# A change to a kernel

A Trainium2 kernel in raw Bass. Each change is traced through the code before it is run; then its result is given, and at the end why.

## The inputs

The reference program's inputs, by name, type and shape:

~~~text
x: float32 [128, 64, 128]
ctx_1024: float32 [128, 64, 128]
L0_xattn_w: float32 [1, 1, 128]
L0_xattn_u: float32 [1, 1, 128]
L0_ffn_Ws1: float32 [128, 512]
L0_ffn_bs1: float32 [512]
L0_ffn_Ws2: float32 [256, 128]
L0_ffn_bs2: float32 [128]
L0_ffn_We1: float32 [12, 128, 768]
L0_ffn_be1: float32 [12, 768]
L0_ffn_We2: float32 [12, 384, 128]
L0_ffn_be2: float32 [12, 128]
L0_ffn_Wr: float32 [128, 12]
L0_ffn_br: float32 [12]
~~~

## The kernel

This version passes the check below. Parts that the changes do not touch are left out, as marked.

~~~python
from contextlib import ExitStack
import concourse.bass as bass
from concourse import mybir
ALU = mybir.AluOpType
ACT = mybir.ActivationFunctionType
AX = mybir.AxisListType
F32 = mybir.dt.float32
F16 = mybir.dt.float16
BF16 = mybir.dt.bfloat16
I32 = mybir.dt.int32
U32 = mybir.dt.uint32
PE = mybir.EngineType.PE
P = 128
# ... lines 14 to 17 left out
def xattn_ffn_kernel(nc, x, ctx_in, w, u, Ws1, bs1, Ws2, bs2, We1, be1, We2, be2, Wr, br, out):
    BATCH, T_LEN, C = x.shape
    E = Wr.shape[1]
    N = BATCH * T_LEN
    G = 1024
    J = G // P
    H = G // 2
    JH = H // P
    NG = N // G
# ... lines 27 to 29 left out
    S = 256
    NT = 2 * N // S + E - 1
    CAP = N + S
    ROW = P + 2
    W = 5
    PADROW = E * CAP
    NOWHERE = 1 << 20
    assert C == P and KR == 3 and KS == 2 and NG % 2 == 0 and E == 12 and H % T_LEN == 0
# ... lines 38 to 40 left out
    sorted_d = nc.dram_tensor("sorted_rows", (E * CAP + S, ROW), F32, kind="Internal").ap()
    parts_d = nc.dram_tensor("bias_parts", (3, (E + 1) * C), BF16, kind="Internal").ap()
    y_d = nc.dram_tensor("expert_out", (2 * N, P), F32, kind="Internal").ap()
    yg_d = y_d.rearrange("(g j p k) c -> g p j (k c)", j=J, p=P, k=2)
    with ExitStack() as ctx:
        def sb(name, shape, dt):
            return ctx.enter_context(nc.sbuf_tensor(name, shape, dt))
        def ps(name, shape, dt):
            return ctx.enter_context(nc.psum_tensor(name, shape, dt))
        def sem(name):
            return ctx.enter_context(nc.semaphore(name))
        acc = sb("acc", [P, NG * J, C], F32)
        w1h = sb("w1h", [P, E * 2 * HR], F16)
        w1l = sb("w1l", [P, E * 2 * HR], F16)
        w2 = sb("w2", [P, E * KR, C], F32)
# ... lines 56 to 58 left out
        s2 = sb("s2", [P, KS, C], F32)
# ... lines 60 to 68 left out
        b2s = sb("b2s", [3, (E + 1) * C], BF16)
        ewu = sb("ewu", [P, 2], F32)
        decay = sb("decay", [P, 2 * H + 1], F32)
        identf = sb("identf", [P, P], F32)
        identh = sb("identh", [P, P], F16)
        diagu = sb("diagu", [P, P], F32)
        before = sb("before", [P, P], BF16)
        ones = sb("ones", [P, P], BF16)
        epsc = sb("epsc", [P, 1], F32)
        scale1 = sb("scale1", [P, NG * J], F32)
        bias1 = sb("bias1", [P, NG * J], F32)
        eidx = sb("eidx", [P, E], F32)
        ebase = sb("ebase", [P, E], F32)
        hist = sb("hist", [P, E], BF16)
# ... lines 83 to 92 stand in the diff
        ct = sb("ct", [P, 2, J, C], F32)
        ek = sb("ek", [P, 2, 2, 2, H], F32)
        fw = sb("fw", [P, 2, 2 * H + 1], F32)
        bw = sb("bw", [P, 2, 2 * H + 1], F32)
        nsig = sb("nsig", [P, 2, J, C], F32)
# ... lines 98 to 108 left out
        xn = sb("xn", [P, J, C], F32)
        rows = sb("rows", [P, 2, J, 2, ROW], F32)
# ... lines 111 to 126 left out
        b2f = hidw[0:E + 1, 0:C]
        b2r = hidw[0:E + 1, C:2 * C]
        b2t = hidw[0:E + 1, 2 * C:4 * C].bitcast(BF16)[:, 0:3 * C].rearrange("p (m c) -> p m c", m=3)
        NF = NG // 2 * J
        xnw = xn[:, :, :].rearrange("p j c -> p (j c)")
        first = [xnw[:, b * 16 * NF:(b + 1) * 16 * NF] for b in range(2)]
# ... lines 133 to 141 stand in the diff
        fww = fw[:, :, :].rearrange("p a n -> p (a n)")
        tgl = fww[:, 0:KR * S].rearrange("p (k n) -> p k n", k=KR)
        nsigw = nsig[:, :, :, :].rearrange("p a j c -> p (a j c)")
        tyo = nsigw[:, 0:W * S].rearrange("p (s h c) -> p s h c", s=W, h=2)
        ekw = ek[:, :, :, :, :].rearrange("p a h v n -> p (a h v n)")
        thid = ekw[:, 0:W * KR * S].rearrange("p (s k n) -> p s k n", s=W, k=KR)
# ... lines 148 to 152 left out
        p_rt = ps("p_rt", [P, 512], F32)
        p_g = ps("p_g", [P, H], F32)
        p_a = ps("p_a", [P, H], F32)
        p_y = ps("p_y", [P, H], F32)
        p_lg = p_rt[:, 0:J * E]
# ... lines 158 to 163 stand in the diff
        p_ty = p_y
        passed = sem("passed")
        x_in = [sem(f"x_in{b}") for b in range(2)]
        first_bn = sem("first_bn")
        first_mv = sem("first_mv")
# ... lines 169 to 176 left out
        parts_in = sem("parts_in")
# ... lines 178 to 218 left out
        gl_done = sem("gl_done")
        hid_done = sem("hid_done")
        yp_done = sem("yp_done")
        acc_done = sem("acc_done")
        whi_done = sem("whi_done")
# ... lines 224 to 229 stand in the diff
        t_out = [sem(f"t_out{k}") for k in range(W)]
        txp_done = sem("txp_done")
        tx_done = sem("tx_done")
        tg_done = sem("tg_done")
        ta_done = sem("ta_done")
# ... lines 235 to 242 left out
        SW_LOADS, POOL_CONSTS, DVE_CONSTS, META, TABS = 16 * 10, 18, 11, 3, 4
        LNS = 7
        def grp(i, c):
            return 2 * i + c
        def turn(i, c):
            return i + c // 2 + 1
        def steps(eng, body):
# ... lines 250 to 252 left out
            with eng.Fori(2, NG // 2) as i:
                body(i, 0)
                body(i, 1)
            body(NG // 2, 0)
            body(NG // 2, 1)
            body(NG // 2 + 1, 0)
# ... lines 259 to 266 stand in the diff
        def ifat(eng, i, c, back, sm, value):
            if not isinstance(i, int) or grp(i, c) >= back:
                eng.wait_ge(sm, value)
        def alone(eng):
            eng.sem_inc(passed, 1)
        with nc.Block() as block:
            @block.sync
            def _(sp):
                def loads(i, c):
                    if not stages(i, c)[0]:
# ... lines 277 to 295 left out
                def body(i, c):
                    loads(i, c)
                    if isinstance(i, int) and grp(i, c) in (0, 1):
                        for g in range(grp(i, c) * NG // 2, (grp(i, c) + 1) * NG // 2):
                            sp.dma_start(acc[:, g * J:(g + 1) * J, :], xg_d[g, :, :, :]).then_inc(x_in[grp(i, c)], 16)
                    weights(i, c)
                    if isinstance(i, int) and grp(i, c) == 1:
                        sp.wait_ge(dve_const, DVE_CONSTS)
                        sp.dma_start(parts_d.rearrange("m (e c) -> e m c", c=C), b2t[:, :, :]).then_inc(parts_out, 16)
                        sp.wait_ge(pool_const, POOL_CONSTS)
                        sp.dma_start(sorted_d[PADROW:PADROW + S, :].rearrange("(h p) r -> p h r", p=P),
                                     pad[:, :, :]).then_inc(pad_out, 16)
                        sp.wait_ge(parts_out, 16)
                        sp.dma_start(b2s[:, :], parts_d).then_inc(parts_in, 16)
                    if isinstance(i, int) and grp(i, c) == 2:
# ... lines 311 to 319 stand in the diff
                sp.wait_ge(w2_in, 16)
                for k in range(2):
                    sp.wait_ge(scat[k], 16 * 2 * J * (NG // 2))
            @block.gpsimd
            def _(pool):
                n = [0]
                def const(ins):
                    n[0] += 1
                    ins.then_inc(pool_const, 1)
                def behind(ins):
                    pool.wait_ge(pool_const, n[0])
                    const(ins())
                const(nc.gpsimd.memset(identf[:, :], 0.0))
                behind(lambda: nc.gpsimd.affine_select(out=identf[:, :], in_=identf[:, :], compare_op=ALU.not_equal,
                                                       fill=1.0, base=0, pattern=[[-1, P]], channel_multiplier=1))
                const(nc.gpsimd.memset(identh[:, :], 0.0))
                behind(lambda: nc.gpsimd.affine_select(out=identh[:, :], in_=identh[:, :], compare_op=ALU.not_equal,
                                                       fill=1.0, base=0, pattern=[[-1, P]], channel_multiplier=1))
                const(nc.gpsimd.memset(ones[:, :], 1.0))
                const(nc.gpsimd.memset(before[:, :], 1.0))
                behind(lambda: nc.gpsimd.affine_select(out=before[:, :], in_=before[:, :], compare_op=ALU.is_ge,
                                                       fill=0.0, base=-1, pattern=[[1, P]], channel_multiplier=-1))
                const(nc.gpsimd.memset(epsc[:, :], EPS))
                const(nc.gpsimd.memset(hist[:, :], 0.0))
                const(nc.gpsimd.iota(eidx[:, :], pattern=[[1, E]], base=0, channel_multiplier=0,
                                     allow_small_or_imprecise_dtypes=True))
                const(nc.gpsimd.iota(ebase[:, :], pattern=[[CAP, E]], base=0, channel_multiplier=0,
# ... lines 347 to 353 stand in the diff
                for h in range(2):
                    const(nc.gpsimd.memset(fw[:, h, 0:1], 0.0))
                const(nc.gpsimd.memset(bw[:, :, 2 * H:2 * H + 1], 0.0))
                assert n[0] == POOL_CONSTS
                def chain(sm, base, stat, guessed, v, m, r, guess, scale, bias, sign, free):
                    def small(n, out, in0, in1):
                        if not (isinstance(base, int) and base == 0 and n == 0):
                            pool.wait_ge(sm, base + n)
                            alone(pool)
                        if isinstance(in1, tuple):
                            ins = nc.gpsimd.tensor_scalar(out, in0, in1[0], in1[1], *in1[2:])
                        else:
                            ins = nc.gpsimd.tensor_tensor(out, in0, in1, ALU.mult)
                        ins.then_inc(sm, 1)
                    small(0, v, stat[:, :, 1], (EPS, None, ALU.add))
                    small(1, m, stat[:, :, 0], (-1.0, None, ALU.mult))
# ... lines 370 to 372 left out
                    small(4, r, r, (-0.5 * sign, 1.5 * sign, ALU.mult, ALU.add))
# ... lines 374 to 376 left out
                def firstnorm(b):
# ... lines 378 to 382 left out
                    of = slice(b * NF, (b + 1) * NF)
                    chain(first_step, LNS * b, mv1[b], guessed, lnv1[b], lnm1[b], lnr1[b], lng1[b],
                          scale1[:, of], bias1[:, of], -1.0, lambda: None)
                def secondnorm(i, c):
# ... lines 387 to 392 left out
                    def free():
                        if not isinstance(i, int) or g >= 1:
# ... lines 395 to 398 left out
                def low(i, c):
# ... lines 400 to 402 left out
                    nc.gpsimd.tensor_tensor(rows[:, k, :, 0, C // 2:C].bitcast(F16), xn[:, :, :],
                                            rows[:, k, :, 0, 0:C // 2].bitcast(F16), ALU.subtract).then_inc(lo_done, 1)
                def dispatch(i, c):
# ... lines 406 to 410 left out
                    pool.wait_ge(rows_done, g + 1)
                    alone(pool)
                    for j in range(J):
                        for m in range(2):
                            pool.indirect_dma_start(
# ... lines 416 to 422 stand in the diff
                        low(i, c - 2)
                    if end:
                        secondnorm(i, c - 1)
                    if ffn:
                        dispatch(i, c - 3)
                steps(pool, body)
            @block.scalar
            def _(act):
# ... lines 431 to 443 left out
                def reciprocal(i, c, h):
                    n = 2 * grp(i, c) + h
                    act.wait_ge(den_done, n + 1)
                    if not (isinstance(i, int) and n == 0):
# ... lines 448 to 457 left out
                def gelu(i, c, h, f):
                    n = 4 * grp(i, c) + 2 * h + f
                    act.wait_ge(upg_done, n + 1)
                    if not (isinstance(i, int) and n <= 1):
# ... lines 462 to 486 left out
                def sigmoids(i, c):
                    k, g = c % 2, grp(i, c)
                    if isinstance(i, int) and g % (NG // 2) == 0:
                        act.wait_ge(first_step, LNS * (g // (NG // 2) + 1))
                    ifat(act, i, c, 2, den_done, 2 * (g - 2) + 2)
                    alone(act)
                    for j in range(J):
                        ins = nc.scalar.activation(nsig[:, k, j, :], acc[:, g * J + j, :], ACT.Exp,
                                                   scale=scale1[:, bass.ds(g * J + j, 1)],
                                                   bias=bias1[:, bass.ds(g * J + j, 1)])
                    ins.then_inc(nsig_done, 1)
                def normed(i, c):
                    k, g = c % 2, grp(i, c)
                    act.wait_ge(ln_step, LNS * (g + 1))
                    if isinstance(i, int) and g == 0:
# ... lines 502 to 508 left out
                def high(i, c):
                    k, g = c % 2, grp(i, c)
                    act.wait_ge(xn_done, g + 1)
                    ifat(act, i, c, 2, xTp_done, 2 * (g - 2) + 2)
                    ifat(act, i, c, 2, scat[k], 16 * 2 * J * (turn(i, c) - 1))
                    alone(act)
# ... lines 515 to 521 stand in the diff
                        exps(i, c, 0)
                    if ffn:
                        outx(i, c - 3, 0)
                        outx(i, c - 3, 1)
                    if begin:
                        exps(i, c, 1)
                    if isinstance(i, int) and grp(i, c) in (0, 1):
                        firstguess(grp(i, c))
                    if begin:
                        sigmoids(i, c)
                    if norm:
                        normed(i, c - 2)
                    if begin:
                        reciprocal(i, c, 0)
                    if norm:
                        high(i, c - 2)
                    if end:
                        guess(i, c - 1)
                    if ffn:
# ... lines 541 to 546 left out
                        if end or norm:
# ... lines 548 to 551 left out
            def _(dve):
                n = [0]
                def const(ins, wait=True):
                    n[0] += 1
                    ins.then_inc(dve_const, 1)
                    if wait:
                        dve.wait_ge(dve_const, n[0])
# ... lines 559 to 561 left out
                const(nc.vector.tensor_copy(decay[:, :], ewu[:, 0:1].to_broadcast([P, 2 * H + 1])))
                const(nc.vector.memset(decay[:, 0:2 * H + 1:T_LEN], 0.0), False)
                const(nc.vector.tensor_scalar(diagu[:, :], identf[:, :], ewu[:, 1:2], None, ALU.mult), False)
                const(nc.vector.tensor_scalar(vup[:, :], vcol[:, :], UP, None, ALU.mult), False)
                const(nc.vector.scalar_tensor_tensor(s1l[:, :], s1f[:, :], UP, s1h[:, :], ALU.mult, ALU.subtract), False)
                const(nc.vector.scalar_tensor_tensor(wrl[:, :], wrf[:, :], UP, wrh[:, :], ALU.mult, ALU.subtract), False)
                const(nc.vector.tensor_scalar(b2r[:, :], b2f[:, :], UP, None, ALU.mult))
                const(nc.vector.tensor_copy(b2t[:, 0, :], b2r[:, :]))
                const(nc.vector.tensor_tensor(b2f[:, :], b2r[:, :], b2t[:, 0, :], ALU.subtract))
# ... lines 571 to 576 stand in the diff
                    nc.vector.tensor_tensor(ek[:, c % 2, h, 0, :], ek[:, c % 2, h, 1, :], p_ct[:, :],
                                            ALU.mult).then_inc(ekv_done, 1)
                def scan(i, c, h):
                    g = grp(i, c)
                    dve.wait_ge(ekv_done, 2 * g + h + 1)
                    ifat(dve, i, c, 1, np_done, 2 * (g - 1) + h + 1)
                    src = ek[:, c % 2, h, :, :].rearrange("p v n -> p (v n)")
                    nc.vector.tensor_tensor_scan(fw[:, h, 1:2 * H + 1], decay[:, 0:2 * H], src, 0.0,
                                                 ALU.mult, ALU.add).then_inc(swept, 1)
                    nc.vector.tensor_tensor_scan(back(bw[:, h, 0:2 * H]), back(decay[:, 1:2 * H + 1]), back(src), 0.0,
                                                 ALU.mult, ALU.add).then_inc(swept, 1)
                    dve.wait_ge(swept, 4 * g + 2 * h + 2)
                    nc.vector.memset(fw[:, h, T_LEN:2 * H + 1:T_LEN], 0.0)
                    nc.vector.memset(bw[:, h, 0:2 * H:T_LEN], 0.0).then_inc(scan_done, 1)
                def back(a):
                    p, (_, m) = a.ap[0], a.ap[-1]
                    return bass.AP(a.tensor, a.offset + m - 1, [list(p), [-1, m]])
                def den(i, c, h):
# ... lines 595 to 597 left out
                    if not (isinstance(i, int) and g == 0 and h == 0):
                        dve.wait_ge(x2_done, 2 * g + h)
                    nc.vector.scalar_tensor_tensor(dens[:, :], nsig[:, k, h * JH:(h + 1) * JH, :].rearrange("p j c -> p (j c)"),
                                                   1.0, p_den[:, :], ALU.add, ALU.mult).then_inc(den_done, 1)
                def add(i, c, h):
# ... lines 603 to 606 left out
                    nc.vector.tensor_tensor(dens[:, :], dens[:, :], rcp[:, :], ALU.mult).then_inc(newton, 1)
                    nc.vector.tensor_tensor(rcp[:, :], p_num[:, :], rcp[:, :], ALU.mult).then_inc(quo_done, 1)
                    dve.wait_ge(quo_done, n + 1)
                    nc.vector.scalar_tensor_tensor(rcp[:, :], dens[:, :], 2.0, rcp[:, :], ALU.subtract, ALU.mult).then_inc(newton, 1)
                    dve.wait_ge(newton, 2 * n + 2)
                    at = acc[:, bass.ds(g * J + h * JH, JH), :].rearrange("p j c -> p (j c)")
                    nc.vector.tensor_tensor(at, at, rcp[:, :], ALU.subtract).then_inc(x2_done, 1)
                def geglu(i, c, h, f):
# ... lines 615 to 619 left out
                    if isinstance(i, int) and n == 0:
                        dve.wait_ge(parts_out, 16)
                    nc.vector.scalar_tensor_tensor(hid[:, h, f, :], p_a[:, :], vup[:, E * 2 * KR + f:E * 2 * KR + f + 1],
                                                   gl[:, f, :], ALU.add, ALU.mult).then_inc(hid_done, 1)
                def addffn(i, c, h):
                    g = grp(i, c)
                    dve.wait_ge(yp_done, 2 * g + h + 1)
                    at = acc[:, bass.ds(g * J + h * JH, JH), :].rearrange("p j c -> p (j c)")
                    nc.vector.scalar_tensor_tensor(at, p_y[:, :], DOWN, at, ALU.mult, ALU.add).then_inc(acc_done, 1)
                def route(i, c):
# ... lines 630 to 632 left out
                    ifat(dve, i, c, 1, tab_step, TABS * g)
                    ifat(dve, i, c, 1, meta_done, META * g)
                    nc.vector.scalar_tensor_tensor(lg[:, :, :], p_lg.rearrange("p (j e) -> p j e", e=E), DOWN,
                                                   brb[:, None, :].to_broadcast([P, J, E]), ALU.mult, ALU.add).then_inc(rt_step, 1)
# ... lines 637 to 646 left out
                    nc.vector.tensor_tensor(diff[:, :], top[:, :, 0], top[:, :, 1], ALU.subtract).then_inc(diff_done, 1)
                    ins.then_inc(rt_step, 1)
                    dve.wait_ge(rt_step, 5 * g + 3)
                    nc.vector.tensor_tensor(oneh[:, :, :, :], topi[:, :, 0:2, None].to_broadcast([P, J, 2, E]),
                                            eidx[:, None, None, :].to_broadcast([P, J, 2, E]),
                                            ALU.is_equal).then_inc(rt_step, 1)
                    dve.wait_ge(rt_step, 5 * g + 4)
                    ifat(dve, i, c, 1, pf_done, g)
                    nc.vector.tensor_tensor(both[:, :, :], oneh[:, :, 0, :], oneh[:, :, 1, :], ALU.add).then_inc(both_done, 1)
                def assign(i, c):
                    k, g = c % 2, grp(i, c)
                    meta = rows[:, k, :, :, :]
                    dve.wait_ge(pf_done, g + 1)
                    nc.vector.tensor_tensor(place[:, :, :], p_pf.rearrange("p (j e) -> p j e", e=E),
                                            ebase[:, None, :].to_broadcast([P, J, E]), ALU.add).then_inc(rt_step, 1)
                    nc.vector.tensor_reduce(seen[:, :], both[:, :, :].rearrange("p j e -> p e j"), AX.X, ALU.add).then_inc(tab_step, 1)
                    nc.vector.tensor_copy(meta[:, :, :, P + 1].bitcast(I32), dest[:, :, :]).then_inc(meta_done, 1)
                    dve.wait_ge(rt_step, 5 * g + 5)
                    nc.vector.tensor_tensor(placed[:, :, :, :], oneh[:, :, :, :],
                                            place[:, :, None, :].to_broadcast([P, J, 2, E]), ALU.mult).then_inc(tab_step, 1)
                    dve.wait_ge(tab_step, TABS * g + 1)
                    nc.vector.tensor_tensor(hist[:, :], hist[:, :], seen[:, :], ALU.add).then_inc(tab_step, 1)
                    dve.wait_ge(meta_done, META * g + 1)
                    nc.vector.tensor_scalar(dest[:, :, :], dest[:, :, :], 2.0 * G, None, ALU.add).then_inc(tab_step, 1)
                    dve.wait_ge(tab_step, TABS * g + 2)
                    with nc.allow_low_precision(reason="a row's number, a whole number below 2**24"):
                        nc.vector.tensor_reduce(slot[:, k, :, :], placed[:, :, :, :], AX.X, ALU.add).then_inc(slot_done, 1)
                def weigh(i, c):
                    k, g = c % 2, grp(i, c)
                    meta = rows[:, k, :, :, :]
                    dve.wait_ge(tdiff_done, g + 1)
                    nc.vector.tensor_scalar(meta[:, :, 0, P], tdiff[:, :], DOWN / 2, DOWN / 2, ALU.mult, ALU.add).then_inc(meta_done, 1)
                    nc.vector.tensor_scalar(meta[:, :, 1, P], tdiff[:, :], -DOWN / 2, DOWN / 2, ALU.mult, ALU.add).then_inc(meta_done, 1)
                def firststats(b):
                    dve.wait_ge(x_in[b], 16 * (NG // 2))
                    alone(dve)
                    for t in range(NF):
                        ins = nc.vector.bn_stats(bns1[b][:, t, :], acc[:, b * NF + t, :])
# ... lines 685 to 687 left out
                    for t in range(NF):
# ... lines 689 to 704 left out
                def weights(i, c):
                    for e in experts(i, c):
                        dve.wait_ge(whi_done, e + 1)
                        nc.vector.scalar_tensor_tensor(w1l[:, e * 2 * HR:(e + 1) * 2 * HR], wst[:, e % 2, :], UP,
                                                       w1h[:, e * 2 * HR:(e + 1) * 2 * HR],
                                                       ALU.mult, ALU.subtract).then_inc(wlo_done, 1)
                def second(i, c):
                    k, g = c % 2, grp(i, c)
# ... lines 713 to 730 stand in the diff
                        den(i, c, 0)
                    if end:
# ... lines 733 to 790 stand in the diff
                pe.wait_ge(pool_const, POOL_CONSTS)
                nc.tensor.transpose(p_vec, vrow[:, :], identf[0:NB, 0:NB]).then_inc(pe_const, 1)
                pe.wait_ge(act_const, 4)
                pe.wait_ge(dve_const, DVE_CONSTS)
                def ctxT(i, c, h):
# ... lines 796 to 798 left out
                    if not (isinstance(i, int) and g == 0 and h == 0):
# ... lines 800 to 802 left out
                    for j in range(JH):
                        ins = nc.tensor.transpose(p_ct[:, j * P:(j + 1) * P], ct[:, k, h * JH + j, :], identf[:, :])
                    ins.then_inc(ctxT_done, 1)
                def sums(i, c, h, v):
# ... lines 807 to 810 left out
                    if not (isinstance(i, int) and n == 0):
                        pe.wait_ge(used, n)
                    for j in range(JH):
                        to = bank[:, j * P:(j + 1) * P]
                        a = v * H + j * P
                        nc.tensor.matmul(to, fw[:, h, a:a + P], identf[:, :], start=True, stop=False)
                        nc.tensor.matmul(to, bw[:, h, a + 1:a + 1 + P], identf[:, :], start=False, stop=False)
# ... lines 818 to 820 left out
                def turnx(i, c, h):
                    k, g = c % 2, grp(i, c)
                    pe.wait_ge(lo_done, g + 1)
                    if not (isinstance(i, int) and g == 0 and h == 0):
                        pe.wait_ge(xT_done, 2 * g + h)
                    for l in range(2):
                        for j in range(JH):
                            ins = nc.tensor.transpose(
                                p_xT[:, l, j * P:(j + 1) * P],
                                rows[:, k, h * JH + j, 0, l * (C // 2):(l + 1) * (C // 2)].bitcast(F16), identh[:, :])
# ... lines 831 to 843 left out
                def prefix(i, c):
# ... lines 845 to 848 left out
                    for j in range(J - 1):
                        nc.tensor.matmul(p_pf[:, (j + 1) * E:J * E], ones[:, :],
                                         both[:, j:j + 1, :].to_broadcast([P, J - 1 - j, E]), start=False, stop=False)
                    nc.tensor.matmul(p_pf, ones[:, :], hist[:, None, :].to_broadcast([P, J, E]),
# ... lines 853 to 858 left out
                def upg(i, c, h, f):
# ... lines 860 to 862 left out
                    if f == 1 and h == 0:
                        pe.wait_ge(ekv_done, min(2 * (g + 3) + 2, 2 * NG) if isinstance(i, int) else 2 * (g + 3) + 2)
                    if not (isinstance(i, int) and n <= 1):
                        pe.wait_ge(gl_done, n - 1)
                    up((p_g, p_ct)[f], HS, i, c, h, f).then_inc(upg_done, 1)
                def upa(i, c, h, f):
                    g = grp(i, c)
                    n = 4 * g + 2 * h + f
                    pe.wait_ge(xT_done, 2 * g + h + 1)
                    if not (isinstance(i, int) and n == 0):
                        pe.wait_ge(hid_done, n)
                    up(p_a, 0, i, c, h, f).then_inc(upa_done, 1)
# ... lines 875 to 884 stand in the diff
                            nc.tensor.matmul(to, hid[:, h, f, j * P:(j + 1) * P], s2[:, f, :], start=(f == 0), stop=False)
# ... lines 886 to 901 stand in the diff
                    if ffn:
                        prefix(i, c - 3)
# ... lines 904 to 909 stand in the diff
                    if ffn:
                        upa(i, c - 3, 0, 1)
# ... lines 912 to 923 stand in the diff
                if not first:
                    which[-1] = fetch(table[0:1, bass.ds(W * i - 1, 1)])[0] if kind == PE else None
                for c in range(W):
                    body(i, c, which, first, last)
            def fetch(values):
                return nc.values_load_multi_w_load_instructions(values, engines=[kind], min_val=low, max_val=high,
                    skip_runtime_bounds_check_because='the table is made of numbers in this range')[1]
            round_of(0, True, False)
            with eng.Fori(1, NT // W - 1) as i:
                round_of(i, False, False)
            round_of(NT // W - 1, False, True)
        assert NT % W == 0
        with nc.Block() as block:
            @block.sync
            def _(sp):
                def body(i, c, row, first, last):
                    if not first:
                        sp.wait_ge(t_out[c], 32 * i)
                    sp.dma_start(tin[:, c, :, :], sorted_d[bass.ds(row[c], S), :].rearrange("(h p) r -> p h r", p=P)
                                 ).then_inc(t_in[c], 16)
                tiles(sp, mybir.EngineType.SP, tileR, 0, PADROW, body)
            @block.tensor
            def _(pe):
                def turnx(i, c):
                    t = W * i + c
                    pe.wait_ge(t_in[c % W], 16 * (i + c // W + 1))
                    if not (isinstance(i, int) and t == 0):
                        pe.wait_ge(tx_done, t)
                    for l in range(2):
                        for h in range(2):
                            ins = nc.tensor.transpose(p_tx[:, 0, l * S + h * P:l * S + (h + 1) * P],
                                                      tin[:, c % W, h, l * (C // 2):(l + 1) * (C // 2)].bitcast(F16),
                                                      identh[:, :])
                    ins.then_inc(txp_done, 1)
                def up(i, c, k, e, first):
# ... lines 959 to 961 left out
                    if not (first and c == 0):
                        pe.wait_ge(thid_done, KR * (t - 1) + k + 1)
                    xh, xl = txT[:, c, 0, :], txT[:, c, 1, :]
                    for bank, off, done in ((p_tg[k], KR + k, tg_done), (p_ta[k], k, ta_done)):
                        to = bank[:, 0:S]
                        cols = bass.ds(e * (2 * HR) + off * P, P)
# ... lines 968 to 970 left out
                def down(i, c, e):
                    t = W * i + c
                    pe.wait_ge(thid_done, KR * t + KR)
                    if not (isinstance(i, int) and t == 0):
                        pe.wait_ge(ty_done, t)
                    for h in range(2):
                        to = p_ty[:, h * P:(h + 1) * P]
                        for k in range(KR):
                            nc.tensor.matmul(to, thid[:, c % W, k, h * P:(h + 1) * P],
                                             w2[:, bass.ds(e * KR + k, 1), :], start=(k == 0), stop=False)
                        ins = nc.tensor.matmul(to, ones[0:3, :], b2s[:, bass.ds(e * C, C)], start=False, stop=True)
                    ins.then_inc(typ_done, 1)
                def body(i, c, expert, first, last):
                    if first and c == 0:
# ... lines 985 to 987 left out
                    up(i, c, 0, e, first)
                    up(i, c, 1, e, first)
                    if not (first and c == 0):
                        down(i, c - 1, expert[c - 1])
                    if not (last and c + 2 >= W):
                        turnx(i, c + 2)
                    up(i, c, 2, e, first)
                    if last and c == W - 1:
                        down(i, c, e)
                tiles(pe, PE, tileE, 0, E - 1, body)
            @block.scalar
            def _(act):
                def outx(i, c, first):
                    t = W * i + c
                    act.wait_ge(txp_done, t + 1)
                    if not (first and c < W):
                        act.wait_ge(ta_done, KR * (t - W) + KR)
                    nc.scalar.activation(txT[:, c % W, :, :], p_tx[:, 0, 0:2 * S].rearrange("p (l n) -> p l n", l=2),
                                         ACT.Copy).then_inc(tx_done, 1)
                def body(i, c, expert, first, last):
                    t, e = W * i + c, expert[c]
                    if first and c == 0:
                        outx(i, 0, first)
                        outx(i, 1, first)
                    for k in range(KR):
                        act.wait_ge(tg_done, KR * t + k + 1)
                        if not (first and c == 0):
                            act.wait_ge(thid_done, KR * (t - 1) + k + 1)
                        alone(act)
                        nc.scalar.activation(tgl[:, k, :], p_tg[k][:, 0:S], ACT.Gelu, scale=DOWN,
                                             bias=vcol[:, bass.ds(e * (2 * KR) + KR + k, 1)]).then_inc(tgl_done, 1)
                        if k == 1 and not (last and c + 2 >= W):
                            outx(i, c + 2, first)
                tiles(act, mybir.EngineType.Activation, tileE, 0, E - 1, body)
            @block.vector
            def _(dve):
# ... lines 1024 to 1032 left out
                def body(i, c, expert, first, last):
                    t, e = W * i + c, expert[c]
                    for k in range(KR):
# ... lines 1036 to 1039 left out
                        nc.vector.scalar_tensor_tensor(thid[:, c, k, :], p_ta[k][:, 0:S],
                                                       vup[:, bass.ds(e * (2 * KR) + k, 1)], tgl[:, k, :],
                                                       ALU.add, ALU.mult).then_inc(thid_done, 1)
# ... lines 1043 to 1048 left out
            def _(pool):
# ... lines 1050 to 1062 left out
                for c in range(W):
                    pool.wait_ge(t_out[c], 32 * (NT // W))
        with nc.Block() as block:
            @block.sync
            def _(sp):
# ... lines 1068 to 1073 left out
                def store(i, c):
                    g = grp(i, c)
                    sp.wait_ge(sum_done, g + 1)
                    sp.dma_start(og_d[g, :, :, :], acc[:, bass.ds(g * J, J), :]).then_inc(out_done, 16)
# ... lines 1078 to 1085 left out
                sp.wait_ge(out_done, 16 * NG)
            @block.vector
            def _(dve):
                with dve.Fori(0, NG // 2) as i:
                    for c in range(2):
                        g = grp(i, c)
                        at = acc[:, bass.ds(g * J, J), :]
                        dve.wait_ge(y_in[c], 16 * (i + 1))
                        nc.vector.tensor_tensor(at, at, ybuf[:, c, :, 0, :], ALU.add).then_inc(add1, 1)
                        dve.wait_ge(add1, g + 1)
                        nc.vector.tensor_tensor(at, at, ybuf[:, c, :, 1, :], ALU.add).then_inc(sum_done, 1)
# ... lines 1097 to 1114 left out
~~~

## The check

Each version is built for the chip and then run in the instruction-level simulator with its race detector on. The run must end, and the outputs must be finite and agree with the reference within bounds. A version can fail by a data race, a semaphore race, a deadlock, NaN or inf, wrong values, a read of memory that it has not written, or a refusal by the build. The simulator fills memory that was never written with NaN and refuses most reads of bytes that still belong to an earlier tile. The race detector takes semaphore waits and drains, with what follows from them, as order. Queue order serves between TensorE's matmuls and transposes, except in the row-tile case below; on another engine it does not order a compute instruction's write after an earlier compute instruction's read, whatever the distance. It also counts as data races, when nothing orders them, two engines on one PSUM bank and 32-partition quadrant, reads included; two matmuls from different row tiles of one tiling mode into one bank and quadrant; and two Pool instructions in which different Q7 cores both read or both write the same 16 partitions, the cores being counted from each operand's start partition. A wait on an engine's compute instruction covers its earlier compute instructions. Most reads of SBUF or PSUM bytes last written under another tensor's name are refused, padding included.

## Change 1, to the kernel above

~~~diff
--- before.py
+++ after.py
@@ -83,10 +83,10 @@
         dest = sb("dest", [P, J, 2], F32)
         pad = sb("pad", [P, 2, ROW], F32)
         counts = sb("counts", [P, E], F32)
-        tab = sb("tab", [1, 8, E], F32)
-        tabi = sb("tabi", [1, 2, E], I32)
-        tilev = sb("tilev", [1, 8, NT], F32)
-        tileno = sb("tileno", [1, NT], F32)
+        tabi = sb("tabi", [P, 2, E], I32)
+        tab = sb("tab", [P, 6, E], F32)
+        tcol = sb("tcol", [P, 6], F32)
+        tileno = sb("tileno", [P, 1], F32)
         tileE = sb("tileE", [1, NT], I32)
         tileR = sb("tileR", [1, NT], I32)
         padat = sb("padat", [1, E], I32)
@@ -133,9 +133,7 @@
         bns1 = [f[:, 0:6 * NF].rearrange("p (t k) -> p t k", k=6) for f in first]
         mv1 = [f[:, 6 * NF:8 * NF].rearrange("p (t k) -> p t k", k=2) for f in first]
         lnl1, lng1, lnv1, lnm1, lnr1 = ([f[:, (8 + k) * NF:(9 + k) * NF] for f in first] for k in range(5))
-        tile3 = bw[:, :, :].rearrange("p a n -> p (a n)")[0:1, 0:NT * E].rearrange("p (t e) -> p t e", e=E)
-        tile3b = bw[:, :, :].rearrange("p a n -> p (a n)")[0:1, 1024:1024 + NT * E].rearrange("p (t e) -> p t e", e=E)
-        assert NT * E <= 1024 and 2 * 16 * NF <= J * C
+        assert NT <= P and 2 * 16 * NF <= J * C
         ctw = ct[:, :, :, :].rearrange("p a j c -> p (a j c)")
         tin = ctw[:, 0:W * 2 * ROW].rearrange("p (s h r) -> p s h r", s=W, h=2)
         txT = hidw[:, 0:W * S].bitcast(F16).rearrange("p (s l n) -> p s l n", s=W, l=2)
@@ -158,6 +156,7 @@
         p_pf = p_rt[:, 128:128 + J * E]
         p_cnt = p_rt[:, 256:256 + E]
         p_vec = p_rt[:, 384:384 + NB]
+        p_tile = p_rt[0:1, 0:2 * P]
         p_tg = [p_ct, p_num, p_den]
         p_ta = [p_g, p_a, p_rt]
         p_tx = p_xT
@@ -224,6 +223,8 @@
         wlo_done = sem("wlo_done")
         cnt_done = sem("cnt_done")
         tab_step = sem("tab_step")
+        tcol_done = sem("tcol_done")
+        trow_done = sem("trow_done")
         tab_done = sem("tab_done")
         padded = sem("padded")
         t_in = [sem(f"t_in{k}") for k in range(W)]
@@ -259,8 +260,8 @@
         def stages(i, c):
             if isinstance(i, int):
                 s = grp(i, c)
-                return s < NG, 1 <= s <= NG, 2 <= s <= NG + 1, 3 <= s <= NG + 2
-            return True, True, True, True
+                return s < NG, 1 <= s <= NG, 2 <= s <= NG + 1, 3 <= s <= NG + 2, 4 <= s
+            return True, True, True, True, True
         def experts(i, c):
             when = {0: (0, 1), 1: (2, 3, 4), 2: (5, 6, 7), NG: (8, 9), NG + 1: (10, 11)}
             return when.get(grp(i, c), ()) if isinstance(i, int) else ()
@@ -311,9 +312,11 @@
                         sp.dma_start(w2[:, :, :], We2.rearrange("e (k p) d -> p (e k) d", p=P)).then_inc(w2_in, 16)
                 steps(sp, body)
                 sp.wait_ge(tab_done, 1)
+                ends = nc.values_load_multi_w_load_instructions(
+                    padat[0:1, :], engines=[mybir.EngineType.SP], min_val=0, max_val=PADROW - S,
+                    skip_runtime_bounds_check_because="a region's first row and a count of at most N rows")[1]
                 for e in range(E):
-                    at = sp.value_load(padat[0:1, e:e + 1], min_val=e * CAP, max_val=e * CAP + N)
-                    sp.dma_start(sorted_d[bass.ds(at, S), :].rearrange("(h p) r -> p h r", p=P),
+                    sp.dma_start(sorted_d[bass.ds(ends[e], S), :].rearrange("(h p) r -> p h r", p=P),
                                  pad[:, :, :]).then_inc(padded, 16)
                 sp.wait_ge(pad_out, 16)
                 sp.wait_ge(padded, 16 * E)
@@ -347,7 +350,7 @@
                                      allow_small_or_imprecise_dtypes=True))
                 const(nc.gpsimd.iota(dest[:, :, :], pattern=[[2 * P, J], [1, 2]], base=0, channel_multiplier=2,
                                      allow_small_or_imprecise_dtypes=True))
-                const(nc.gpsimd.iota(tileno[:, :], pattern=[[1, NT]], base=0, channel_multiplier=0,
+                const(nc.gpsimd.iota(tileno[:, :], pattern=[[1, 1]], base=0, channel_multiplier=1,
                                      allow_small_or_imprecise_dtypes=True))
                 const(nc.gpsimd.memset(pad[:, :, :], 0.0))
                 behind(lambda: nc.gpsimd.memset(pad[:, :, P + 1:P + 2].bitcast(I32), NOWHERE))
@@ -416,7 +419,7 @@
                                 out=sorted_d, out_offset=bass.IndirectOffsetOnAxis(ap=slot[:, k, j, m:m + 1], axis=0),
                                 in_=rows[:, k, j, m, :], in_offset=None).then_inc(scat[k], 16)
                 def body(i, c):
-                    begin, end, norm, ffn = stages(i, c)
+                    begin, end, norm, ffn, tail = stages(i, c)
                     if isinstance(i, int) and grp(i, c) in (0, 1):
                         firstnorm(grp(i, c))
                     if norm:
@@ -515,7 +518,7 @@
                     nc.scalar.activation(rows[:, k, :, 0, 0:C // 2].bitcast(F16), xn[:, :, :],
                                          ACT.Copy).then_inc(hi_done, 1)
                 def body(i, c):
-                    begin, end, norm, ffn = stages(i, c)
+                    begin, end, norm, ffn, tail = stages(i, c)
                     if end:
                         reciprocal(i, c - 1, 1)
                     if begin:
@@ -571,6 +574,7 @@
                 const(nc.vector.tensor_copy(b2t[:, 1, :], b2f[:, :]))
                 const(nc.vector.tensor_tensor(b2t[:, 2, :], b2f[:, :], b2t[:, 1, :], ALU.subtract))
                 assert n[0] == DVE_CONSTS
+                dve.sem_inc(acc_done, 1)
                 def ekv(i, c, h):
                     g = grp(i, c)
                     dve.wait_ge(ek_done, 2 * g + h + 1)
@@ -713,18 +717,23 @@
                     dve.wait_ge(lo_done, g + 1)
                     nc.vector.tensor_copy(rows[:, k, :, 1, 0:C], rows[:, k, :, 0, 0:C]).then_inc(rows_done, 1)
                 def body(i, c):
-                    begin, end, norm, ffn = stages(i, c)
+                    begin, end, norm, ffn, tail = stages(i, c)
                     s = grp(i, c)
                     if end:
                         add(i, c - 1, 1)
                     if begin:
                         ekv(i, c, 0)
+                    if tail:
+                        addffn(i, c - 4, 0)
+                    if begin:
                         scan(i, c, 0)
                     if isinstance(i, int) and s in (0, 1):
                         firststats(s)
                     if begin:
                         ekv(i, c, 1)
                         scan(i, c, 1)
+                    if tail:
+                        addffn(i, c - 4, 1)
                     if ffn:
                         route(i, c - 3)
                     if begin:
@@ -733,58 +742,62 @@
                         stats(i, c - 1)
                     if begin:
                         add(i, c, 0)
+                    if ffn and not begin:
+                        assign(i, c - 3)
                     if ffn:
-                        assign(i, c - 3)
                         weigh(i, c - 3)
+                    if isinstance(i, int) and s == NG + 2:
+                        table()
+                    if ffn:
                         geglu(i, c - 3, 0, 0)
                         geglu(i, c - 3, 0, 1)
                     if begin:
                         den(i, c, 1)
                     if ffn:
                         geglu(i, c - 3, 1, 0)
-                        addffn(i, c - 3, 0)
+                        if begin:
+                            assign(i, c - 3)
                         geglu(i, c - 3, 1, 1)
                     if norm:
                         second(i, c - 2)
                     weights(i, c)
-                    if ffn:
-                        addffn(i, c - 3, 1)
+                def table():
+                    n = [TABS * NG]
+                    def link(ins):
+                        n[0] += 1
+                        ins.then_inc(tab_step, 1)
+                        dve.wait_ge(tab_step, n[0])
+                    def row(k):
+                        return tab[:, k, :]
+                    def col(k):
+                        return tcol[:, k:k + 1]
+                    dve.wait_ge(cnt_done, 1)
+                    link(nc.vector.tensor_copy(counts[:, :], p_cnt))
+                    nc.vector.tensor_tensor(padat[:, :], counts[0:1, :], ebase[0:1, :], ALU.add).then_inc(tab_done, 1)
+                    link(nc.vector.tensor_scalar(tabi[:, 0, :], counts[:, :], float(S - 1), None, ALU.add))
+                    link(nc.vector.tensor_scalar(tabi[:, 1, :], tabi[:, 0, :], S.bit_length() - 1, None,
+                                                 ALU.logical_shift_right))
+                    link(nc.vector.tensor_copy(row(0), tabi[:, 1, :]))
+                    link(nc.vector.memset(row(2), 1.0))
+                    link(nc.vector.tensor_tensor_scan(row(1), row(2), row(0), 0.0, ALU.mult, ALU.add))
+                    link(nc.vector.tensor_tensor(row(3), row(1), row(0), ALU.subtract))
+                    link(nc.vector.scalar_tensor_tensor(row(4), row(3), -float(S), ebase[:, :], ALU.mult, ALU.add))
+                    link(nc.vector.tensor_scalar(row(5), row(1), tileno[:, 0:1], None, ALU.is_le))
+                    link(nc.vector.tensor_reduce(col(2), row(5), AX.X, ALU.add))
+                    link(nc.vector.tensor_scalar(row(2), eidx[:, :], col(2), None, ALU.is_equal))
+                    link(nc.vector.tensor_tensor(row(3), row(2), row(4), ALU.mult))
+                    link(nc.vector.tensor_reduce(col(3), row(3), AX.X, ALU.add))
+                    link(nc.vector.scalar_tensor_tensor(col(4), tileno[:, :], float(S), col(3), ALU.mult, ALU.add))
+                    link(nc.vector.tensor_scalar(col(5), tileno[:, :], -float(S), float(PADROW), ALU.mult, ALU.add))
+                    link(nc.vector.tensor_scalar(col(0), col(2), float(E), None, ALU.is_ge))
+                    link(nc.vector.scalar_tensor_tensor(col(1), col(5), col(0), col(4), ALU.mult, ALU.add))
+                    nc.vector.tensor_scalar(col(0), col(2), float(E - 1), None, ALU.min).then_inc(tcol_done, 1)
+                    dve.wait_ge(trow_done, 1)
+                    nc.vector.tensor_copy(tileE[:, :], p_tile[:, 0:NT]).then_inc(tab_done, 1)
+                    nc.vector.tensor_copy(tileR[:, :], p_tile[:, P:P + NT]).then_inc(tab_done, 1)
                 steps(dve, body)
-                n = [TABS * NG]
-                def link(ins):
-                    n[0] += 1
-                    ins.then_inc(tab_step, 1)
-                    dve.wait_ge(tab_step, n[0])
-                def row(k):
-                    return tab[:, k, :]
-                def trow(k):
-                    return tilev[:, k, :]
-                dve.wait_ge(cnt_done, 1)
-                link(nc.vector.tensor_copy(counts[:, :], p_cnt))
-                link(nc.vector.tensor_scalar(tabi[:, 0, :], counts[0:1, :], float(S - 1), None, ALU.add))
-                link(nc.vector.tensor_scalar(tabi[:, 1, :], tabi[:, 0, :], S.bit_length() - 1, None,
-                                             ALU.logical_shift_right))
-                link(nc.vector.tensor_copy(row(0), tabi[:, 1, :]))
-                link(nc.vector.memset(row(2), 1.0))
-                link(nc.vector.tensor_tensor_scan(row(1), row(2), row(0), 0.0, ALU.mult, ALU.add))
-                link(nc.vector.tensor_tensor(row(3), row(1), row(0), ALU.subtract))
-                link(nc.vector.scalar_tensor_tensor(row(4), row(3), -float(S), ebase[0:1, :], ALU.mult, ALU.add))
-                link(nc.vector.tensor_tensor(tile3[:, :, :], tileno[:, :, None].to_broadcast([1, NT, E]),
-                                             tab[:, 1:2, :].to_broadcast([1, NT, E]), ALU.is_ge))
-                link(nc.vector.tensor_reduce(trow(0), tile3[:, :, :], AX.X, ALU.add))
-                link(nc.vector.tensor_scalar(tileE[:, :], trow(0), float(E - 1), None, ALU.min))
-                link(nc.vector.tensor_tensor(tile3b[:, :, :], eidx[0:1, None, :].to_broadcast([1, NT, E]),
-                                             tilev[:, 0, :, None].to_broadcast([1, NT, E]), ALU.is_equal))
-                link(nc.vector.tensor_tensor(tile3[:, :, :], tile3b[:, :, :], tab[:, 4:5, :].to_broadcast([1, NT, E]),
-                                             ALU.mult))
-                link(nc.vector.tensor_reduce(trow(1), tile3[:, :, :], AX.X, ALU.add))
-                link(nc.vector.tensor_scalar(trow(2), tileno[:, :], float(S), None, ALU.mult))
-                link(nc.vector.tensor_tensor(trow(3), trow(1), trow(2), ALU.add))
-                link(nc.vector.tensor_scalar(trow(4), trow(2), -1.0, float(PADROW), ALU.mult, ALU.add))
-                link(nc.vector.tensor_scalar(trow(5), trow(0), float(E), None, ALU.is_ge))
-                link(nc.vector.tensor_tensor(trow(6), trow(4), trow(5), ALU.mult))
-                link(nc.vector.tensor_tensor(tileR[:, :], trow(3), trow(6), ALU.add))
-                nc.vector.tensor_tensor(padat[:, :], counts[0:1, :], ebase[0:1, :], ALU.add).then_inc(tab_done, 1)
+                for h in range(2):
+                    addffn(NG // 2 - 1, 1, h)
             @block.tensor
             def _(pe):
                 pe.wait_ge(sw_in, SW_LOADS)
@@ -875,10 +888,7 @@
                 def down(i, c, h):
                     g = grp(i, c)
                     pe.wait_ge(hid_done, 4 * g + 2 * h + 2)
-                    if not (isinstance(i, int) and g == 0 and h == 0):
-                        pe.wait_ge(acc_done, 2 * g + h)
-                    else:
-                        pe.wait_ge(parts_in, 16)
+                    pe.wait_ge(acc_done, 2 * g + h + 1)
                     for j in range(JH):
                         to = p_y[:, j * P:(j + 1) * P]
                         for f in range(KS):
@@ -886,16 +896,23 @@
                         ins = nc.tensor.matmul(to, ones[0:3, :], b2s[:, E * C:(E + 1) * C], start=False, stop=True)
                     ins.then_inc(yp_done, 1)
                 def body(i, c):
-                    begin, end, norm, ffn = stages(i, c)
+                    begin, end, norm, ffn, tail = stages(i, c)
+                    if isinstance(i, int) and grp(i, c) == 3:
+                        pe.wait_ge(parts_in, 16)
                     if begin:
                         ctxT(i, c, 0)
                     if ffn:
                         turnx(i, c - 3, 0)
+                    if tail:
+                        down(i, c - 4, 0)
+                    if ffn:
                         turnx(i, c - 3, 1)
                     if begin:
                         ctxT(i, c, 1)
                     if ffn:
                         router(i, c - 3)
+                    if tail:
+                        down(i, c - 4, 1)
                     if begin:
                         sums(i, c, 0, 1)
                         sums(i, c, 0, 0)
@@ -904,6 +921,8 @@
                         upg(i, c - 3, 0, 0)
                         upa(i, c - 3, 0, 0)
                         upg(i, c - 3, 0, 1)
+                    if isinstance(i, int) and grp(i, c) == NG + 2:
+                        table()
                     if begin:
                         sums(i, c, 1, 1)
                         sums(i, c, 1, 0)
@@ -912,12 +931,17 @@
                         upg(i, c - 3, 1, 0)
                         upa(i, c - 3, 1, 0)
                         upg(i, c - 3, 1, 1)
-                        down(i, c - 3, 0)
                         upa(i, c - 3, 1, 1)
-                        down(i, c - 3, 1)
+                def table():
+                    pe.wait_ge(tab_step, TABS * NG)
+                    nc.tensor.matmul(p_cnt, ones[:, :], hist[:, :], start=True, stop=True).then_inc(cnt_done, 1)
+                    pe.wait_ge(tcol_done, 1)
+                    for k in range(2):
+                        ins = nc.tensor.transpose(p_tile[:, k * P:(k + 1) * P], tcol[:, k:k + 1], identf[:, :])
+                    ins.then_inc(trow_done, 1)
                 steps(pe, body)
-                pe.wait_ge(tab_step, TABS * NG)
-                nc.tensor.matmul(p_cnt, ones[:, :], hist[:, :], start=True, stop=True).then_inc(cnt_done, 1)
+                for h in range(2):
+                    down(NG // 2 - 1, 1, h)
         def tiles(eng, kind, table, low, high, body):
             def round_of(i, first, last):
                 which = {c: v for c, v in enumerate(fetch(table[0:1, bass.ds(W * i, W)]))}
~~~

### Trace

1. The diff in order.
 - Buffers: `tab` becomes [P, 6, E], `tabi` [P, 2, E], new `tcol` [P, 6], `tileno` [P, 1]; `tilev`, `tile3` and `tile3b` go.
 - PSUM: new view `p_tile = p_rt[0:1, 0:2 * P]`.
 - Semaphores: `tcol_done` and `trow_done` are new.
 - `stages` gains `tail` (4 <= s).
 - SP: one multi-load of `padat` instead of 12 single loads.
 - Pool: `tileno` iota, now one number per partition.
 - ACT: unpacking only.
 - DVE: `dve.sem_inc(acc_done, 1)`; `addffn` moves one step later; `assign` moves behind `weigh` and `geglu(…, 1, 0)` where `begin` holds; `table()` runs at s = NG+2; two last `addffn` follow `steps`.
 - PE: `down` waits `acc_done` 2g+h+1 and moves one step later; `parts_in` is awaited at s = 3; `table()` is added; two last `down` follow.

2. `acc_done` counts. The extra increment gives 1. `down(0,0)` waits 1, `down(0,1)` waits 2, `down(g,h)` waits 2g+h+1. After the `addffn` of index 2g+h-1 the count is 2g+h+1. The first `addffn` needs `yp_done` 1, hence `down(0,0)`, so wait 1 can only be met by the `sem_inc`. The counts agree, and each `p_y` write follows the read of the previous one.

3. Coverage of groups. `tail` at s = 4 … NG+2 handles groups 0 … NG-2; the trailing `down(NG // 2 - 1, 1, h)` and `addffn(NG // 2 - 1, 1, h)` have grp = NG-1. Every group is treated once.

4. Does moving `addffn` leave `hid` reuse open? `geglu(g,h,f)` writes `hid[:, h, f, :]`, last read by `down(g-1,h)`. In that step DVE has already run `addffn(g-1,0)` and `addffn(g-1,1)`, which wait `yp_done` 2(g-1)+h+1. Both reads are finished before the write. The write to `acc` in `addffn` follows the group's statistics and normalisation through the chain from `xT_done` to `hid_done` to `yp_done`.

5. Is there a cycle between DVE and PE? DVE at step s stops in `addffn(s-4,0)` after `ekv(s,0)`. PE reaches `down(s-4,0)` after `ctxT(s,0)` and `turnx(s-3,0)`; the latter needs `lo_done` s-2, which DVE itself awaited in `second` at step s-1, and an `xT_done` from ACT's earlier step. `down(s-4,1)` needs `acc_done` from `addffn(s-4,0)`, already issued, and comes before `sums`. `ctxT(s,1)`'s waits are partly left out. The printed lines show no cycle.

6. `parts_in`: SP issues it at s = 1, PE waits at s = 3, the first `down` comes at s = 4. `b2s` is therefore filled first.

7. The reordered `assign` and `weigh`. With META = 3, each group increments `meta_done` three times: once in `assign` by `nc.vector.tensor_copy(meta[:, :, :, P + 1].bitcast(I32), dest[:, :, :])`, twice in `weigh`. Old order: copy, then the two of `weigh`, so in `assign` the line `dve.wait_ge(meta_done, META * g + 1)` could be met only by the copy. New order where `begin` holds: `weigh` first, the copy third.

8. By hand, s = 3, g = 0 (begin true, so `assign` runs after `geglu(…, 1, 0)`). `weigh` takes `meta_done` to 2. `assign` issues `place`, `seen` (`tab_step` 1), then the copy, which reads `dest` and will make `meta_done` 3. Then come the wait `rt_step` 5, met by `place`; `placed`; the wait `tab_step` 1; `hist`; and `wait_ge(meta_done, 1)`, met by `weigh` already. Next is `nc.vector.tensor_scalar(dest[:, :, :], dest[:, :, :], 2.0 * G, …)`, writing all of `dest`.

9. Does another wait put the copy before that write? `rt_step` 5 is `place`, issued before the copy. `tab_step` TABS*g+1 = 1 is `seen`, also issued before it. A wait covers only earlier instructions than its producer, so neither covers the copy. `tab_step` TABS*g+2 stands after the write. `hist`'s own increment is not awaited here. Nothing remains between the copy's read of `dest` and the write.

10. Does queue order do it? Both instructions are DVE. The check's rule is that on an engine other than TensorE queue order does not order a write after an earlier read, whatever the distance. The Trainium skill's VectorE page likewise says the DRAIN is a start-to-start gap, not a data-visibility fence. So the read and the overwrite are unordered.

11. A middle trip, g = 3: `weigh` brings `meta_done` to 11, the wait asks 10, the copy would make 12. Same gap. At s = NG, where `begin` is false, `assign` precedes `weigh` and the wait covers the copy again; so the gap is present for groups 0 … NG-4.

12. Semaphore view: the increments of `meta_done` all come from DVE in queue order, so the wait's producer is definite; it is simply the wrong one. `route`'s `meta_done` META*g still counts all three of the earlier group.

13. `router` at s = NG writes `p_rt` after a late `assign` of the previous step read `p_pf` there; its waits are left out, so nothing is concluded.

14. `table()`. PE waits `tab_step` TABS*NG, its matmul fills `p_cnt`; DVE links each step by a wait. `tcol` columns 0 and 1 are written on all 128 partitions before `tcol_done`, and the transposes fill row 0 of `p_tile` (2 × 128 fp32, columns 0–255), over `p_lg` and `p_pf`, whose last readers preceded the counted `dest` write. `trow_done` precedes the copies. `padat` is at most (E-1)·CAP + N = PADROW - S, matching the bound. SP waits `tab_done` 1, which is the `padat` write. The chain is ordered.

15. Weighing: the counters, the `hid` and `p_y` reuse and the table hold. The copy from `dest` followed by the in-place update of `dest` loses its order on every schedule, first at group 0, because `weigh` now meets the wait. The expected first failure is a reported data race in SBUF on `dest`.

Verdict before the run: it fails with a data race (chance of passing: 5 in 100).

### Result

The version passed the check.

## Why change 1 passed

A near version failed with a semaphore race:

~~~text
SemaphoreRace: The program ends on core 0 but no engine of the core is ordered after these semaphore increments. Wait for each on core 0 before the program ends (a plain Pool drain also waits for Pool's own DMAs):
  semaphore $115 parts_in: SP (I-85) (incremented it to 16)
~~~

From that version to this one:

~~~diff
--- before.py
+++ after.py
@@ -575,4 +575,5 @@
                 const(nc.vector.tensor_tensor(b2t[:, 2, :], b2f[:, :], b2t[:, 1, :], ALU.subtract))
                 assert n[0] == DVE_CONSTS
+                dve.sem_inc(acc_done, 1)
                 def ekv(i, c, h):
                     g = grp(i, c)
@@ -888,8 +889,5 @@
                     g = grp(i, c)
                     pe.wait_ge(hid_done, 4 * g + 2 * h + 2)
-                    if not (isinstance(i, int) and g == 0 and h == 0):
-                        pe.wait_ge(acc_done, 2 * g + h)
-                    else:
-                        pe.wait_ge(parts_in, 16)
+                    pe.wait_ge(acc_done, 2 * g + h + 1)
                     for j in range(JH):
                         to = p_y[:, j * P:(j + 1) * P]
@@ -900,4 +898,6 @@
                 def body(i, c):
                     begin, end, norm, ffn, tail = stages(i, c)
+                    if isinstance(i, int) and grp(i, c) == 3:
+                        pe.wait_ge(parts_in, 16)
                     if begin:
                         ctxT(i, c, 0)
~~~

The easiest place to break was the first `down`. With the change it first runs at s = 4. `steps` enters `eng.Fori(2, NG // 2)` with `i` = 2, so there `i` is a loop register and `isinstance(i, int)` is false. In the near version that test guarded `pe.wait_ge(parts_in, 16)`, so the bias wait was left out for group 0. Besides the `hid_done` wait, which has nothing to do with the bias load, the only wait then emitted was `acc_done` 2g + h, which is 0 for `down(0, 0)`.

The message fits exactly: SP increments `parts_in` to 16 and no engine is ordered after it. The same gap left PE's matmul with `b2s` without a wait of its own for the DMA that fills it.

This version waits in PE's `body` under `grp(i, c) == 3`, where `i` is still the Python number 1. That line is emitted once, before the loop, and PE runs its queue in order, so each later `down` follows the load. `dve.sem_inc(acc_done, 1)` lets one formula, 2g + h + 1, serve every trip: 1 is met by that increment, and each later value by the `addffn` before it, so `p_y` is read before it is rewritten. The rule that some engine must be ordered after a DMA's semaphore increment before the program ends comes from the message; the order of the waits comes from the code.

On a chip. No chip run of this version is shown, and a pass in the simulator leaves that open.

The trace in hindsight. Step 15 and the verdict went wrong as a forecast: they took the early-met `dve.wait_ge(meta_done, META * g + 1)` as certain proof of a reported race on every schedule. The reading of the waits in steps 8, 9 and 11 stands: where `begin` holds, `weigh` goes first and brings `meta_done` to 3g + 2, and no other printed wait names the copy before the write. The run nevertheless reported no race on `dest`. The printed lines do not settle why.

Step 10 also misused the skill page on VectorE: its stale-read warning concerns a read after a write, whereas here a write follows a read. The page says the next op does not start until the pipe empties, but also that one that is not held starts earlier.

Step 6 counted s = 1, 3 and 4 correctly but did not ask why the wait sits at s = 3. The printed `eng.Fori(2, NG // 2)` shows it: s = 4 is already inside the loop.

To carry over. When a software pipeline delays a stage so that its first trip falls inside the runtime loop, check every first-trip guard of the form `isinstance(i, int) and g == 0` and where its wait is now emitted.
